# A change to a kernel

A Trainium2 kernel in raw Bass. Each change is traced through the code before it is run; then its result is given, and at the end why.

## The inputs

From the reference program:

~~~python
kernel_name = 'mk_adj_resnorm_d2_adj_r2_a4bab5'
_drawn_inputs = setup_inputs
def setup_inputs(seed: int=0):
    np.random.seed(seed)
    _w = jnp.asarray
    def _rec_inputs():
        import jax
        import jax.numpy as jnp
        _gk = jax.random.key(seed)
        x = -0.001003 + 1 * jax.random.normal(jax.random.fold_in(_gk, 1), (6144, 128), jnp.float32)
        _w = (1.0 + jnp.arange(6144, dtype=jnp.float32)) ** (-0.5)
        _w = _w / _w.mean()
        _pij = jnp.clip(0.000651042 * _w[:, None] * _w[None, :], 0.0, 1.0)
        _a = jax.random.uniform(jax.random.fold_in(_gk, 2), (6144, 6144)) < _pij
        adj = _a.astype(jnp.int32)
        return (x, adj)
    x, adj = _rec_inputs()
    def _L0_gnn_setup():
        import jax, jax.numpy as jnp
        import numpy as np
        M = 6144
        N = 6144
        D = 128
        TEMPERATURE = 0.07
        NEG_PAD = jnp.float32(-2 ** 32 + 1)
        key = jax.random.key(seed)
        k1, k2, k3, k4 = jax.random.split(key, 4)
        xx_anchor = jax.random.normal(k1, (M, D), dtype=jnp.float32)
        inp = jax.random.normal(k2, (N, D), dtype=jnp.float32)
        adj = (jax.random.uniform(k3, (M, N)) < 0.002).astype(jnp.int32)
        limit = jnp.sqrt(6.0 / (D + D)).astype(jnp.float32)
        weight = jax.random.uniform(k4, (D, D), minval=-limit, maxval=limit, dtype=jnp.float32)
        return {'xx_anchor': xx_anchor, 'input': inp, 'adj': adj, 'weight': weight}
    _L0_gnn_all = _L0_gnn_setup()
    _L0_gnn_in = {k: v for k, v in _L0_gnn_all.items() if k in ('input', 'weight')}
    del _L0_gnn_all
    def _L1_gnn_setup():
        import jax, jax.numpy as jnp
        import numpy as np
        N = 4096
        IN_F = 128
        OUT_F = 128
        ALPHA = 0.2
        NEG_INF = -9000000000000000.0
        key = jax.random.key(seed)
        k1, k2, k3, k4, k5 = jax.random.split(key, 5)
        mole_out = jax.random.normal(k1, (N, IN_F), dtype=jnp.float32)
        adj = jax.random.randint(k2, (N, N), 0, 2, dtype=jnp.int32)
        W = jax.random.normal(k3, (IN_F, OUT_F), dtype=jnp.float32) / np.sqrt(IN_F)
        a1 = jax.random.normal(k4, (OUT_F,), dtype=jnp.float32) / np.sqrt(2 * OUT_F)
        a2 = jax.random.normal(k5, (OUT_F,), dtype=jnp.float32) / np.sqrt(2 * OUT_F)
        return {'mole_out': mole_out, 'adj': adj, 'W': W, 'a1': a1, 'a2': a2}
    _L1_gnn_all = _L1_gnn_setup()
    _L1_gnn_in = {k: v for k, v in _L1_gnn_all.items() if k in ('W', 'a1', 'a2')}
    del _L1_gnn_all
    return {'x': x, 'adj': adj, 'L0_gnn_input': _L0_gnn_in['input'], 'L0_gnn_weight': _L0_gnn_in['weight'], 'L1_gnn_W': _L1_gnn_in['W'], 'L1_gnn_a1': _L1_gnn_in['a1'], 'L1_gnn_a2': _L1_gnn_in['a2']}
def setup_inputs(seed=0):
    import zlib
    import numpy as np
    out = dict(_drawn_inputs(seed))
    spreads = {}
    factors = {}
    for name, (base, spread) in spreads.items():
        noise = np.random.default_rng([zlib.crc32(name.encode()), seed]).standard_normal(out[name].shape)
        drawn = base * np.exp(spread * noise) if base else spread * noise
        out[name] = jnp.asarray(drawn.astype(out[name].dtype))
    for name, factor in factors.items():
        out[name] = (out[name] * factor).astype(out[name].dtype)
    return out
~~~

## The kernel

This version passes the check below. Parts that the changes do not touch are left out, as marked.

~~~python
import math
from contextlib import ExitStack
import concourse.bass as bass
from concourse import mybir
P = 128
CHUNK = 512
QUARTERS = 4
LAG = 3
PT_SLOTS = 4
PV_LAG = 2
MOVED = 4
PARTS = 8
PART_SLOTS = 4
Z_LEAD = 2
INP_CHUNKS = (1, 2, 3, 3, 3)
GW = 1024
P_SLOTS = 8
HI_SLOTS = 6
LO_SLOTS = 4
LO_LAG = 2
DVE_LOWS = (25, 28, 33, 38, 43)
DVE_LAG = 3
SPLITS = 29
LAST_PLAIN = (44, 45, 47)
HALVED = 6
TEMPERATURE = 0.07
SLOPE = 0.2
EPS = 1e-5
SPLIT_SCALE = 64.0
MASK_BIG = 2.0 ** 60
PROB_SHIFT = 14 * math.log(2.0)
ALU = mybir.AluOpType
ACT = mybir.ActivationFunctionType
AX_X = mybir.AxisListType.X
F32, F16, BF16, F32R = mybir.dt.float32, mybir.dt.float16, mybir.dt.bfloat16, mybir.dt.float32r
I32, U8, U16 = mybir.dt.int32, mybir.dt.uint8, mybir.dt.uint16
def build(nc, x, adj, inp, w0, w1, a1, a2, edge_rows, out):
    N, D = x.shape
    NB = N // P
    C = N // CHUNK
    QW = N // QUARTERS
    QC = C // QUARTERS
    PB = NB // PARTS
    BPC = CHUNK // P
    NSB = 4
    NPT = 2
    PAIRS = C // 2
    NG = N // GW
    GT = GW // P
    UB = PB // 2
    assert D == P and N == 12 * CHUNK and N % GW == 0
    EXP_SCALE = 1.0 / (TEMPERATURE * SPLIT_SCALE * SPLIT_SCALE)
    with ExitStack() as ctx:
        first = ctx.enter_context(ExitStack())
        def sb(name, shape, dt):
            return ctx.enter_context(nc.sbuf_tensor(name, shape, dt))
        def sem(name):
            return ctx.enter_context(nc.semaphore(name))
# ... lines 59 to 70 left out
        def sb0(name, shape, dt):
            return first.enter_context(nc.sbuf_tensor(name, shape, dt))
# ... lines 73 to 83 left out
        MW = MOVED * CHUNK
# ... lines 85 to 111 left out
        u_w, neg_w, v_w = (sb(name, [P, GT, P], F32) for name in ("u_w", "neg_w", "v_w"))
# ... lines 113 to 115 left out
        empty, den, inv = (sb(name, [P, GT], F32) for name in ("empty", "den", "inv"))
        stats8 = sb("stats8", [P, GT, 6], F32)
        moments8 = sb("moments8", [P, GT, 2], F32)
        ve8, rstd8, scaled8, nbias8 = (sb(name, [P, GT], F32) for name in ("ve8", "rstd8", "scaled8", "nbias8"))
        ps = ctx.enter_context(nc.psum_tensor("ps", [P, 8, CHUNK], F32))
        SCORE0, PT0, PV, MISC = 0, NSB, NSB + NPT, NSB + NPT + 1
        w0_sb, w0T, w1T = (x1_all[:, i, :] for i in range(3))
        def scores_bank(c):
            return ps[:, SCORE0 + c % NSB, :]
        def scores_pair(k):
            return ps[:, SCORE0 + 2 * (k % 2):SCORE0 + 2 * (k % 2) + 2, :].rearrange("p b w -> p (b w)")
        def row_pair(par, k):
            return rows[:, par * N + 2 * k * CHUNK:par * N + 2 * (k + 1) * CHUNK]
        def pairs_of(q):
            return ((q + 1) * QC + 1) // 2
        def row_chunk(par, c):
            return rows[:, par * N + c * CHUNK:par * N + (c + 1) * CHUNK]
        ACC0, R_ROW, EX0, OUT3 = 0, 4, 6, 7
        SPARE = EX0
        VALS_BANKS = (2, 3, SPARE)
        mean_ps = ps[:, OUT3, 3 * P:3 * P + 1]
        def vals1_ps(k):
            return ps[:, VALS_BANKS[k % len(VALS_BANKS)], 0:P]
        def split_of(n):
            return (n * 30) % NB < 30 and n not in DVE_LOWS
        def by_dve(g, n):
            return g > 0 and n in DVE_LOWS
        def dves_before(n):
            return sum(m < n for m in DVE_LOWS)
        def dves_until(g, n):
            return len(DVE_LOWS) * (g - 1) + dves_before(n) if g > 0 else 0
        def highs_until(g, n):
            return SPLITS * g + splits_before(n) + dves_until(g, n)
        def plains_until(g, n):
            return NB * g + n - highs_until(g, n)
        def split_in(g, n):
            return split_of(n) and not (g == NG - 1 and n in LAST_PLAIN)
        def highs_of(g):
            return [n for n in range(NB) if split_in(g, n) or by_dve(g, n)]
        def splits_before(n):
            return sum(split_of(m) for m in range(n))
        def acc_half(par, i):
            return ps[:, ACC0 + 2 * par + i, :]
        def out_place(q, k):
            par = q % 2
            if q < NG - 1:
                return (ACC0 + 2 * par, ACC0 + 2 * par + 1, OUT3)[k // 3], k % 3
            return (ACC0 + 2 * par + k // 4, k % 4) if k % 4 < 3 else (R_ROW + k // 4, 0)
        def out_tile(q, k):
            bank, i = out_place(q, k)
            return ps[:, bank, i * (P + 1):(i + 1) * (P + 1)]
        def low_done(eng, g, n):
            if by_dve(g, n):
                eng.wait_ge(dve_lo_set, dves_until(g, n) + 1)
            else:
                eng.wait_ge(lo_set, SPLITS * g + splits_before(n) + 1)
        def values_slot(n):
            return SPLITS + dves_before(n) if n in DVE_LOWS else splits_before(n)
        def h_rows(par):
            return ps[:, ACC0 + 2 * par:ACC0 + 2 * par + 2, :].rearrange("p b (k d) -> p (b k) d", d=P)
        ex_rows = ps[:, EX0:EX0 + 2, :].rearrange("p b (k d) -> p (b k) d", d=P)
        p1_ps = ps[:, EX0:EX0 + 2, :].rearrange("p b w -> p (b w)")
        units = [(q, 0, GT) for q in range(NG - 1)] + [(NG - 1, 0, GT // 2), (NG - 1, GT // 2, GT)]
        def units_of(g):
            return [w for w, unit in enumerate(units) if unit[0] == g]
        def units_until(g):
            return sum(unit[0] < g for unit in units)
        def pair_rows(of, t):
            return of.rearrange("(u p h) d -> u h p d", p=P, h=2)[t // 2, t % 2]
        weights_in = sem("weights_in")
        inp_in = [sem(f"inp_in{i}") for i in range(len(INP_CHUNKS))]
        adj_in = [sem(f"adj_in{q}") for q in range(QUARTERS)]
# ... lines 188 to 229 left out
        p1_set, p1_used = sem("p1_set"), sem("p1_used")
# ... lines 231 to 233 left out
        accT_set, out_done, half_done = sem("accT_set"), sem("out_done"), sem("half_done")
        last_vals_set = sem("last_vals_set")
        empty_set, den_set, inv1_set = sem("empty_set"), sem("den_set"), sem("inv1_set")
        u1w_set, h_set, hneg_set, ex_set = sem("u1w_set"), sem("h_set"), sem("hneg_set"), sem("ex_set")
        v1_set, v_set, stats8_set, moments8_set = sem("v1_set"), sem("v_set"), sem("stats8_set"), sem("moments8_set")
        ve8_set, rstd8_set, scaled8_set, nbias_set = sem("ve8_set"), sem("rstd8_set"), sem("scaled8_set"), sem("nbias_set")
        y_set, y_rest_set = sem("y_set"), sem("y_rest_set")
        y_out = [sem(f"y_out{i}") for i in range(2)]
        def after(eng, s, count):
            if not isinstance(count, int) or count > 0:
                eng.wait_ge(s, count)
        def edges_by_act(t, q):
            return t == 0 and q >= 2
        def edges_until(t, q):
            return QUARTERS * t + q + 1 - (2 if t > 0 else 0)
        def x_step(known):
            return 10 if known == 0 else 5
        def z_bank(c):
            return ps[:, (PV, MISC)[c % 2], :]
        TURNS = C - MOVED
        ATT_STEP = LAG + PV_LAG + MOVED
        def turn_of(t, c):
            return (1, c - LAG) if c >= LAG else (2, C - LAG + c)
        def turn_number(tile, bc):
            return TURNS * tile + bc - MOVED
        def attend_number(tile, bc):
            return C * tile + (bc - MOVED) % C
        def attend_of(t, c):
            off, i = (1, c - ATT_STEP) if c >= ATT_STEP else (2, C - ATT_STEP + c)
            return t - off, (i + MOVED) % C
        def movedT_loads(tile):
            return 32 * (tile // 2 + 1)
        def tiles(eng, body):
            for t in range(NB + 2):
                body(t, t % 2, t)
        def scores_of(known):
            return known is None or known < NB
        def turn_at(known, c):
            if known is None:
                return True
            off, bc = turn_of(known, c)
            return 0 <= known - off < NB and bc >= MOVED
        def ends_tile(known):
            return 2 <= known < NB + 2
        def inp_blocks(i):
            return slice(BPC * sum(INP_CHUNKS[:i]), BPC * sum(INP_CHUNKS[:i + 1]))
        def piece_of(c):
            return next(i for i in range(len(INP_CHUNKS)) if c < sum(INP_CHUNKS[:i + 1]))
        block = ctx.enter_context(nc.Block())
        @block.sync
        def _(sp):
            inp_rows = inp.rearrange("(b p) d -> p b d", p=P)
            def load_inp(i):
                blocks = inp_blocks(i)
                sp.dma_start(inp_sb[:, blocks, :], inp_rows[:, blocks, :]).then_inc(inp_in[i], 16)
            def load_first_adj(q):
                sp.dma_start(adj_sb[:, q, :], pair_rows(adj, 0)[:, q * QW:(q + 1) * QW]).then_inc(adj_in[q], 16)
# ... lines 291 to 304 left out
            def store_edges(t, q):
                if edges_by_act(t, q):
                    sp.wait_ge(first_edges_set, q - 1)
                else:
                    sp.wait_ge(edges_set, edges_until(t, q))
                sp.dma_start(pair_rows(edge_rows, t)[:, q * QW // 2:(q + 1) * QW // 2], edges[:, q, :]).then_inc(edges_out[q], 16)
            def load_xr(tile):
                after(sp, x1_set, tile - 1)
                sp.dma_start(xr[:, tile % 2, :], pair_rows(x, tile)).then_inc(xr_in[tile % 2], 16)
# ... lines 314 to 342 left out
            def move_group(g):
# ... lines 344 to 346 left out
                        sp.dma_start_transpose(edgesT[:, i % PART_SLOTS],
                                               edge_rows[g * GW:(g + 1) * GW, i * PB * P // 2:(i + 1) * PB * P // 2]
                                               ).then_inc(edgesT_in[i % PART_SLOTS], 16)
                if g > 0:
                    for w in units_of(g - 1):
                        q, lo, hi = units[w]
                        sp.wait_ge(y_set, w + 1)
                        after(sp, y_rest_set, w - (NG - 2))
                        sp.dma_start(out.rearrange("(u p h) d -> p u h d", p=P, h=2)[:, (GT * q + lo) // 2:(GT * q + hi) // 2],
                                     y_w[:, q % 2, lo:hi].rearrange("p (u h) d -> p u h d", h=2)).then_inc(y_out[q % 2], 16)
            for g in range(NG + 1):
                move_group(g)
            for i in range(2):
                sp.wait_ge(y_out[i], 16 * sum(unit[0] % 2 == i for unit in units))
        @block.gpsimd
        def _(pool):
            nc.gpsimd.memset(ident[:], 0.0).then_inc(const_set, 1)
            nc.gpsimd.memset(consts[:], -0.5).then_inc(const_set, 1)
            nc.gpsimd.memset(averager[:], 1.0 / P).then_inc(avg_set, 1)
            nc.gpsimd.memset(w1_c[:, P:P + 1], 1.0 / P).then_inc(avg_set, 1)
            pool.wait_ge(const_set, 2)
            nc.gpsimd.affine_select(out=ident[:], in_=ident[:], compare_op=ALU.not_equal, fill=1.0, base=0,
                                    pattern=[[-1, P]], channel_multiplier=1).then_inc(ident_set, 1)
            def vals_scale(c):
                b = slice(c * BPC, (c + 1) * BPC)
                pool.wait_ge(inp_turned, c + 1)
                nc.gpsimd.tensor_scalar(inp_sb[:, b, :], inp_sb[:, b, :], SPLIT_SCALE, 0.0, ALU.mult,
                                        ALU.add).then_inc(vals_scaled, 1)
            def vals_low(c):
                b = slice(c * BPC, (c + 1) * BPC)
                pool.wait_ge(vals_hi, c + 1)
                nc.gpsimd.tensor_tensor(vals[:, b, P:2 * P], inp_sb[:, b, :], vals[:, b, 0:P],
                                        ALU.subtract).then_inc(vals_lo, 1)
            def make_edges(t, q):
                after(pool, edges_out[q], 16 * t)
                pool.wait_ge(mask_set, QUARTERS * t + q + 1)
                nc.gpsimd.tensor_scalar(edge_bytes[:, q, :], neg_mask[:, q, :], 1.0 / MASK_BIG, 1.0, ALU.mult,
                                        ALU.add).then_inc(edges_set, 1)
            for c in range(4):
                vals_scale(c)
# ... lines 387 to 403 left out
            def score_cols(j):
                pool.wait_ge(x1_set, j + 1)
                x1 = x1_all[:, j, :]
                pool.wait_ge(wa_copied, 1)
                after(pool, s_set, j)
                nc.gpsimd.tensor_tensor(s_prod[:], x1.rearrange("p (a d) -> p a d", a=1).to_broadcast([P, 2, P]), wa_rep[:],
                                        ALU.mult).then_inc(s_prod_set, 1)
                if j == 0:
                    nc.gpsimd.tensor_copy(x1_total[:], x1).then_inc(total_set, 1)
                else:
                    pool.wait_ge(total_set, j)
                    nc.gpsimd.tensor_tensor(x1_total[:], x1_total[:], x1, ALU.add).then_inc(total_set, 1)
            def moved_low(tile, i):
                pool.wait_ge(moved_hi_set, MOVED * tile + i + 1)
                if tile == 0:
                    pool.wait_ge(vals_lo, MOVED)
                if tile >= 1:
                    pool.wait_ge(movedT_in[(tile - 1) % 2], movedT_loads(tile - 1))
                nc.gpsimd.tensor_tensor(moved_lo[:, i * CHUNK:(i + 1) * CHUNK], row_chunk(tile % 2, i),
                                        moved_hi[:, i * CHUNK:(i + 1) * CHUNK], ALU.subtract).then_inc(moved_lo_set, 1)
            def tile_rstd(t, par, known):
# ... lines 425 to 447 left out
                if t == NB + 1:
                    pool.wait_ge(ve_set, NB)
                    nc.gpsimd.tensor_tensor(small[:, 4:5], small[:, 3:4], consts[:, 0:1], ALU.pow).then_inc(rstd_set, 1)
                elif ends_tile(known):
                    tile = t - 2
                    pool.wait_ge(att_out, tile + 1)
                    pool.wait_ge(xr_in[par], 16 * (t // 2))
                    nc.gpsimd.tensor_tensor(xr[:, par, :], att[:, 0:P], xr[:, par, :], ALU.add).then_inc(u1_set, 1)
                    pool.wait_ge(u1_set, tile + 1)
                    nc.gpsimd.tensor_tensor(xr[:, par, :], att[:, P:2 * P], xr[:, par, :], ALU.add).then_inc(u_set, 1)
                    pool.wait_ge(ve_set, tile + 1)
                    nc.gpsimd.tensor_tensor(small[:, 4:5], small[:, 3:4], consts[:, 0:1], ALU.pow).then_inc(rstd_set, 1)
                    pool.wait_ge(rstd_set, tile + 1)
                    nc.gpsimd.tensor_scalar(x1_all[:, tile, :], xr[:, par, :], moments[:, 0:1], small[:, 4:5], ALU.subtract,
                                            ALU.mult).then_inc(x1_set, 1)
                    score_cols(tile)
            tiles(pool, tile_rstd)
            def low_part(g, n):
                m = highs_until(g, n)
                pool.wait_ge(hi_set, m + 1)
                after(pool, lo_used, m + 1 - LO_SLOTS)
                nc.gpsimd.tensor_tensor(p1_lo[:, m % LO_SLOTS, :], p1[:, (NB * g + n) % P_SLOTS, :],
                                        p1_hi[:, m % HI_SLOTS, :].bitcast(F32), ALU.subtract).then_inc(lo_set, 1)
            def rstd_of(w):
                q, lo, hi = units[w]
                column = slice(lo, hi)
                pool.wait_ge(moments8_set, w + 1)
                nc.gpsimd.tensor_scalar(ve8[:, column].rearrange("p (k a) -> p k a", a=1), moments8[:, column, 1:2], EPS, None,
                                        ALU.add).then_inc(ve8_set, 1)
                pool.wait_ge(ve8_set, w + 1)
                nc.gpsimd.tensor_tensor(rstd8[:, column], ve8[:, column], consts[:, column], ALU.pow).then_inc(rstd8_set, 1)
                pool.wait_ge(rstd8_set, w + 1)
                nc.gpsimd.tensor_tensor(scaled8[:, column].rearrange("p (k a) -> p k a", a=1), moments8[:, column, 0:1],
                                        rstd8[:, column].rearrange("p (k a) -> p k a", a=1), ALU.mult).then_inc(scaled8_set, 1)
            for g in range(NG + 1):
                for n in range(NB):
                    if g < NG and split_in(g, n):
                        low_part(g, n)
                    if g > 0 and n == 26:
                        for w in units_of(g - 1):
                            rstd_of(w)
        @block.tensor
        def _(pe):
# ... lines 491 to 493 left out
            def turn_w1():
                pe.wait_ge(weights_in, 48)
                nc.tensor.transpose(ps[:, PV, 3 * P:4 * P], w1_sb[:], ident[:]).then_inc(wT_turned, 1)
            def make_wa():
                pe.wait_ge(wT_copied, 1)
                for k in range(2):
                    nc.tensor.matmul(ps[:, PV, k * P:(k + 1) * P], a21[:, k:k + 1].to_broadcast([P, P]), w1T, start=True,
                                     stop=True)
                pe.wait_ge(avg_set, 2)
                nc.tensor.matmul(ps[:, PV, 2 * P:3 * P], averager[:], w1_sb[:], start=True, stop=True).then_inc(wa_made, 1)
            def turn_x(t, par):
                pe.wait_ge(xq_in, 16 * (t + 1))
                nc.tensor.transpose(ps[:, MISC, 0:P], xq[:], ident[:]).then_inc(x_turned, 1)
            def turn_inp(c):
                pe.wait_ge(inp_in[piece_of(c)], 16)
                after(pe, inpT_copied, c - 1)
                for b in range(BPC):
                    mm = nc.tensor.transpose(ps[:, PT0 + c % 2, b * P:(b + 1) * P],
                                             inp_sb[:, c * BPC + b, :], ident[:])
                mm.then_inc(inp_turned, 1)
            def make_z(c):
                pe.wait_ge(inpT_copied, c + 1)
                after(pe, z_lo, c - 1)
                nc.tensor.matmul(z_bank(c), w0T, row_chunk(1, c), start=True, stop=True).then_inc(z_made, 1)
# ... lines 518 to 589 left out
            def spread_r(g):
                for k in range(GT):
                    row = ps[:, R_ROW + k // 4, :].rearrange("p (u d h) -> p u h d", d=P, h=2)[:, k % 4 // 2, k % 2, :]
                    mm = nc.tensor.transpose(row, r_col[:, GT * g + k:GT * g + k + 1].to_broadcast([P, P]), ident[:])
                mm.then_inc(r_ready, 1)
            def low_products(g, n, halves=(0, 1)):
                m = highs_until(g, n)
                low_done(pe, g, n)
                for i in halves:
                    mm = nc.tensor.matmul(acc_half(g % 2, i), vals1_hi[:, values_slot(n), :],
                                          p1_lo[:, m % LO_SLOTS, i * CHUNK:(i + 1) * CHUNK], start=False,
                                          stop=(g < NG - 1 and n == highs_of(g)[-1]))
                if 1 in halves:
                    mm.then_inc(lo_used, 1)
            def products(g, n, halves=(0, 1)):
                if g == 0:
                    pe.wait_ge(vals1_set, n + 1)
                if split_in(g, n) or by_dve(g, n):
                    k = values_slot(n)
                    m = highs_until(g, n)
                    pe.wait_ge(hi_set, m + 1)
                    if g == 0:
                        pe.wait_ge(vals1_lo_set, k + 1)
                    if g == 1 and by_dve(g, n):
                        pe.wait_ge(late_lo_set, dves_before(n) + 1)
                    for v in (vals1_hi, vals1_lo):
                        for i in halves:
                            mm = nc.tensor.matmul(acc_half(g % 2, i), v[:, k, :],
                                                  p1_hi[:, m % HI_SLOTS, i * CHUNK:(i + 1) * CHUNK],
                                                  start=(n == 0 and v is vals1_hi), stop=False)
                    if 1 in halves:
                        mm.then_inc(hi_used, 1)
                else:
                    pe.wait_ge(p1_set, NB * g + n + 1)
                    if split_of(n):
                        pe.wait_ge(last_vals_set, len(LAST_PLAIN))
                    for i in halves:
                        mm = nc.tensor.matmul(acc_half(g % 2, i), vals1[:, n, :],
                                              p1[:, (NB * g + n) % P_SLOTS, i * CHUNK:(i + 1) * CHUNK],
                                              start=(n == 0), stop=(g == NG - 1 and n == NB - 1))
                    if n == NB - 1 and g == NG - 1:
                        mm.then_inc(half_done, 1)
                    elif 1 in halves:
                        mm.then_inc(p1_used, 1)
            def finish_unit(w):
                q, lo, hi = units[w]
                pe.wait_ge(accT_set, q + 1 if lo == 0 else q + 2)
                after(pe, v_set, w if q < NG - 1 else NG - 1)
                accT_pairs = accT[:].rearrange("d (u p h) -> d u h p", p=P, h=2)
                for k in range(lo, hi):
                    mm = nc.tensor.matmul(out_tile(q, k), accT_pairs[:, k // 2, k % 2, :], w1_c[:], start=True, stop=True)
                mm.then_inc(out_done, 1)
            def mean_of_wh():
                pe.wait_ge(total_set, NB - 1)
                nc.tensor.matmul(mean_ps, x1_total[:], averager[:, 0:1], start=True, stop=False)
                pe.wait_ge(x1_set, NB)
                nc.tensor.matmul(mean_ps, x1_all[:, NB - 1, :], averager[:, 0:1], start=False, stop=True).then_inc(mean_turned, 1)
                pe.wait_ge(mean_repd, 1)
                nc.tensor.matmul(ps[:, OUT3, P:2 * P], mean_rep[:], w1_c[:, 0:P], start=True, stop=True).then_inc(mean_made, 1)
# ... lines 649 to 653 left out
            for g in range(NG):
                after(pe, v1_set, g - 1)
                for n in range(NB if g < NG - 1 else NB - HALVED):
                    if n == NB - 3 and g < NG - 1:
                        pe.wait_ge(p1_set, NB * (g + 1))
                        spread_r(g + 1)
                    products(g, n)
# ... lines 661 to 672 left out
            for i in range(2):
                for n in range(NB - HALVED, NB):
                    if n == NB - 1:
                        for m in highs_of(NG - 1)[early:]:
                            low_products(NG - 1, m, (i,))
                    products(NG - 1, n, (i,))
                    if i == 1 and n == NB - HALVED + 2:
                        finish_unit(units_of(NG - 1)[0])
            finish_unit(units_of(NG - 1)[1])
        @block.scalar
        def _(act):
            act.wait_ge(w0_turned, 1)
            nc.scalar.copy(w0T, ps[:, PV, 0:P]).then_inc(w0_copied, 1)
            def inpT_out(c):
                act.wait_ge(inp_turned, c + 1)
                nc.scalar.copy(row_chunk(1, c), ps[:, PT0 + c % 2, :]).then_inc(inpT_copied, 1)
            def z_high(c):
                act.wait_ge(z_made, c + 1)
                nc.scalar.activation(zT[:, 0, c * CHUNK:(c + 1) * CHUNK], z_bank(c), ACT.Copy,
                                     scale=SPLIT_SCALE).then_inc(z_hi, 1)
            def vals_high(c):
                b = slice(c * BPC, (c + 1) * BPC)
                act.wait_ge(vals_scaled, c + 1)
                nc.scalar.copy(vals[:, b, 0:P], inp_sb[:, b, :]).then_inc(vals_hi, 1)
            def first_edges(q):
                act.wait_ge(mask_set, q + 1)
                nc.scalar.activation(edge_bytes[:, q, :], neg_mask[:, q, :], ACT.Copy, scale=1.0 / MASK_BIG,
                                     bias=1.0).then_inc(first_edges_set, 1)
            def xT_high(t, par):
                act.wait_ge(x_turned, t + 1)
                nc.scalar.activation(xT_hi[:, par, :], ps[:, MISC, 0:P], ACT.Copy, scale=SPLIT_SCALE).then_inc(xT_hi_set, 1)
            inpT_out(0)
            xT_high(0, 0)
# ... lines 706 to 709 left out
            def score_sums(j):
                act.wait_ge(s_prod_set, j + 1)
                for k in range(2):
                    op = nc.scalar.activation(s_prod[:, k, :], s_prod[:, k, :], ACT.Copy, accum_out=s_cols[:, k, j:j + 1])
                op.then_inc(s_set, 1)
            def tile_steps(t, par, known):
                for c in range(C):
# ... lines 717 to 725 left out
                    if c == ATT_STEP and ends_tile(known):
                        act.wait_ge(pv_done, C * (t - 1))
                        after(act, u_set, t - 2)
                        act.wait_ge(scaled_set, t - 1)
                        nc.scalar.activation(att[:], ps[:, PV, 0:2 * P], ACT.Copy, scale=small[:, 2:3]).then_inc(att_out, 1)
                    if turn_at(known, c):
                        off, bc = turn_of(t, c)
# ... lines 733 to 760 left out
            act.wait_ge(s1_clamped, 1)
            nc.scalar.activation(r_col[:], shifted[:, 1, :], ACT.Exp, scale=-(1.0 - SLOPE)).then_inc(r_set, 1)
            act.wait_ge(s2_shifted, 1)
            nc.scalar.activation(d_col[:], shifted[:, 0, :], ACT.Exp, scale=SLOPE).then_inc(d_set, 1)
            nc.scalar.activation(e_col[:], shifted[:, 0, :], ACT.Exp, scale=1.0 - SLOPE).then_inc(e_set, 1)
            act.wait_ge(d_set, 1)
            def make_vals1(n):
                k = splits_before(n)
                if split_of(n):
                    after(act, vals1_lo_set, k + 1 - len(VALS_BANKS))
                nc.scalar.activation(vals1_ps(k) if split_of(n) else vals1[:, n, :], x1_all[:, n, :], ACT.Identity,
                                     scale=d_col[:, n:n + 1], bias=d_col[:, n:n + 1]).then_inc(vals1_set, 1)
                if split_of(n):
                    act.wait_ge(vals1_set, n + 1)
                    nc.scalar.copy(vals1_hi[:, k, :], vals1_ps(k)).then_inc(vals1_hi_set, 1)
            def late_values(n):
                nc.scalar.copy(vals1_hi[:, values_slot(n), :], vals1[:, n, :]).then_inc(late_hi_set, 1)
            def copy_rows(g, n):
                act.wait_ge(p1_set, NB * g + n + 1)
                after(act, dve_lo_set, dves_until(g, n))
                act.wait_ge(v_set, g)
                nc.scalar.copy(p1_ps, p1[:, (NB * g + n) % P_SLOTS, :]).then_inc(p1_copied, 1)
            def high_part(g, n):
                m = highs_until(g, n)
                act.wait_ge(p1_set, NB * g + n + 1)
                after(act, hi_used, m + 1 - HI_SLOTS)
                if m >= HI_SLOTS:
                    low_done(act, *[(a, b) for a in range(g + 1) for b in highs_of(a)][m - HI_SLOTS])
                nc.scalar.copy(p1_hi[:, m % HI_SLOTS, :], p1[:, (NB * g + n) % P_SLOTS, :]).then_inc(hi_set, 1)
            def acc_half_out(i):
                act.wait_ge(half_done, i + 1)
                if i == 0:
                    after(act, out_done, units_until(NG - 1))
                nc.scalar.copy(accT[:, i * CHUNK:(i + 1) * CHUNK], acc_half((NG - 1) % 2, i)).then_inc(accT_set, 1)
            def acc_out(q):
                act.wait_ge(lo_used, highs_until(q + 1, 0))
                after(act, out_done, units_until(q))
                nc.scalar.copy(accT[:], ps[:, ACC0 + 2 * (q % 2):ACC0 + 2 * (q % 2) + 2, :].rearrange("p b w -> p (b w)")
                               ).then_inc(accT_set, 1)
            def elu_parts(w):
                q, lo, hi = units[w]
                h = h_rows(q % 2)
                act.wait_ge(u1w_set, w + 1)
                act.wait_ge(inv1_set, w + 1)
                for k in range(lo, hi):
                    op = nc.scalar.activation(h[:, k, :], u_w[:, k, :], ACT.Copy, scale=inv[:, k:k + 1])
                op.then_inc(h_set, 1)
                act.wait_ge(h_set, w + 1)
                after(act, ex_set, w if q < NG - 1 else NG - 1)
                nc.scalar.activation(neg_w[:, lo:hi, :], h[:, lo:hi, :], ACT.Relu, scale=-1.0).then_inc(hneg_set, 1)
                act.wait_ge(hneg_set, w + 1)
                after(act, v_set, w if q < NG - 1 else NG - 1)
                after(act, dve_lo_set, dves_until(q + 1, 0))
                nc.scalar.activation(ex_rows[:, lo:hi, :], neg_w[:, lo:hi, :], ACT.Exp, scale=-1.0).then_inc(ex_set, 1)
            def normalize(w):
                q, lo, hi = units[w]
                act.wait_ge(scaled8_set, w + 1)
                nc.scalar.activation(nbias8[:, lo:hi], scaled8[:, lo:hi], ACT.Copy, scale=-1.0).then_inc(nbias_set, 1)
                act.wait_ge(nbias_set, w + 1)
                if q >= 2:
                    act.wait_ge(y_out[q % 2], 16 * (q // 2))
                for k in range(lo, hi):
                    if q < NG - 1 or k % 2 == 0:
                        op = nc.scalar.activation(y_w[:, q % 2, k, :], v_w[:, k, :], ACT.Identity, scale=rstd8[:, k:k + 1],
                                                  bias=nbias8[:, k:k + 1])
                op.then_inc(y_set, 1)
            for n in range(4):
                make_vals1(n)
            for g in range(NG + 1):
                for n in range(NB):
# ... lines 831 to 841 left out
                                                 bias=d_col[:, m:m + 1]).then_inc(last_vals_set, 1)
                        act.wait_ge(vals1_set, NB)
                        for m in DVE_LOWS:
                            late_values(m)
                    if g > 0 and n == 14:
                        for i, w in enumerate(units_of(g - 1)):
                            if g == NG:
                                acc_half_out(i)
                            elu_parts(w)
                    if g > 0 and n == 30:
                        for w in units_of(g - 1):
                            normalize(w)
        @block.vector
        def _(dve):
            def weight_sums():
                dve.wait_ge(wa_made, 1)
                nc.vector.tensor_tensor(w1_c[:, 0:P], w1_sb[:], ps[:, PV, 2 * P:3 * P], ALU.subtract).then_inc(w1_centred, 1)
                nc.vector.tensor_copy(wa_rep[:].rearrange("p a d -> p (a d)"), ps[:, PV, 0:2 * P]).then_inc(wa_copied, 1)
            def z_low(c):
                dve.wait_ge(z_hi, c + 1)
                nc.vector.scalar_tensor_tensor(out=zT[:, 1, c * CHUNK:(c + 1) * CHUNK], in0=z_bank(c), scalar=SPLIT_SCALE,
                                               in1=zT[:, 0, c * CHUNK:(c + 1) * CHUNK], op0=ALU.mult,
                                               op1=ALU.subtract).then_inc(z_lo, 1)
            def xT_low(t, par):
                dve.wait_ge(xT_hi_set, t + 1)
                nc.vector.scalar_tensor_tensor(out=xT_lo[:, par, :], in0=ps[:, MISC, 0:P], scalar=SPLIT_SCALE,
                                               in1=xT_hi[:, par, :], op0=ALU.mult, op1=ALU.subtract).then_inc(xT_lo_set, 1)
            def make_mask(t, q, known):
                dve.wait_ge(adj_in[q], 16 * (t + 1))
                after(dve, masked, PAIRS * (t - 1) + pairs_of(q) if known != 0 else 0)
                if known != 0 and edges_by_act(t - 1, q):
                    dve.wait_ge(first_edges_set, q - 1)
                elif known != 0:
                    dve.wait_ge(edges_set, edges_until(t - 1, q))
                nc.vector.tensor_scalar(neg_mask[:, q, :], adj_sb[:, q, :], 0.0, -MASK_BIG, ALU.is_le,
                                        ALU.mult).then_inc(mask_set, 1)
            xT_low(0, 0)
            for c in range(Z_LEAD):
                z_low(c)
            make_mask(0, 0, 0)
            def tile_steps(t, par, known):
                for c in range(C):
# ... lines 884 to 886 left out
                    if scores_of(known) and c % 2 == 1:
# ... lines 888 to 897 left out
                        nc.vector.tensor_tensor_reduce(row_pair(par, k), scores_pair(k),
                                                       neg_mask_row[:, 2 * k * CHUNK:2 * (k + 1) * CHUNK], 1.0, -3.0e38,
                                                       ALU.add, ALU.max, part_max[:, k:k + 1]).then_inc(masked, 1)
                    if turn_at(known, c):
                        off, bc = turn_of(t, c)
# ... lines 903 to 970 left out
            def weights(g, n):
# ... lines 972 to 983 left out
                nc.vector.scalar_tensor_tensor(out=p1[:, (NB * g + n) % P_SLOTS, :],
                                               in0=ps[:, R_ROW:R_ROW + 2, :].rearrange("p b w -> p (b w)"),
                                               scalar=e_col[:, n:n + 1],
                                               in1=edgesT_bytes[:, part % PART_SLOTS, n % PB // 2, n % 2, :],
                                               op0=ALU.max, op1=ALU.mult).then_inc(p1_set, 1)
            def vals1_low(n):
                k = splits_before(n)
                dve.wait_ge(vals1_hi_set, k + 1)
                nc.vector.tensor_tensor(vals1_lo[:, k, :], vals1_ps(k), vals1_hi[:, k, :].bitcast(F32),
                                        ALU.subtract).then_inc(vals1_lo_set, 1)
            def late_values_low(n):
                dve.wait_ge(late_hi_set, dves_before(n) + 1)
                nc.vector.tensor_tensor(vals1_lo[:, values_slot(n), :], vals1[:, n, :],
                                        vals1_hi[:, values_slot(n), :].bitcast(F32), ALU.subtract).then_inc(late_lo_set, 1)
            def low_rows(g, n):
                m = highs_until(g, n)
                dve.wait_ge(p1_copied, dves_until(g, n) + 1)
                dve.wait_ge(hi_set, m + 1)
                after(dve, lo_used, m + 1 - LO_SLOTS)
                nc.vector.tensor_tensor(p1_lo[:, m % LO_SLOTS, :], p1_ps, p1_hi[:, m % HI_SLOTS, :].bitcast(F32),
                                        ALU.subtract).then_inc(dve_lo_set, 1)
            def mean_steps():
                dve.wait_ge(mean_turned, 1)
                nc.vector.tensor_scalar(mean_rep[:], mean_ps.to_broadcast([P, P]), 1.0 / NB, None, ALU.mult).then_inc(mean_repd, 1)
                dve.wait_ge(mean_made, 1)
                nc.vector.tensor_copy(mean_wh[:], ps[:, OUT3, P:2 * P]).then_inc(mean_set, 1)
                dve.wait_ge(mean_set, 1)
            def denominators(w):
                q, lo, hi = units[w]
                starts = [a for a in range(lo, hi) if a == lo or out_place(q, a)[1] == 0]
                runs = list(zip(starts, starts[1:] + [hi]))
                dve.wait_ge(out_done, w + 1)
                def den_of(a, b):
                    bank, i = out_place(q, a)
                    return ps[:, bank, i * (P + 1):(i + b - a) * (P + 1)].rearrange("p (k d) -> p k d", d=P + 1)[:, :, P:P + 1]
                for a, b in runs:
                    op = nc.vector.tensor_scalar(empty[:, a:b].rearrange("p (k a) -> p k a", a=1), den_of(a, b), 0.0, None,
                                                 ALU.is_equal)
                op.then_inc(empty_set, 1)
                dve.wait_ge(empty_set, w + 1)
                for a, b in runs:
                    op = nc.vector.tensor_tensor(den[:, a:b].rearrange("p (k a) -> p k a", a=1), den_of(a, b),
                                                 empty[:, a:b].rearrange("p (k a) -> p k a", a=1), ALU.add)
                op.then_inc(den_set, 1)
            def numerators(w):
                q, lo, hi = units[w]
                dve.wait_ge(den_set, w + 1)
                nc.vector.reciprocal(inv[:, lo:hi], den[:, lo:hi]).then_inc(inv1_set, 1)
                for k in range(lo, hi):
                    op = nc.vector.scalar_tensor_tensor(out=u_w[:, k, :], in0=mean_wh[:], scalar=empty[:, k:k + 1],
                                                        in1=out_tile(q, k)[:, 0:P], op0=ALU.mult, op1=ALU.add)
                op.then_inc(u1w_set, 1)
            def sum_up(w):
                q, lo, hi = units[w]
                dve.wait_ge(hneg_set, w + 1)
                if q >= 1:
                    dve.wait_ge(y_set, w if q < NG - 1 else NG - 1)
                nc.vector.scalar_tensor_tensor(out=v_w[:, lo:hi, :], in0=h_rows(q % 2)[:, lo:hi, :], scalar=0.0,
                                               in1=x1_all[:, GT * q + lo:GT * q + hi, :], op0=ALU.max,
                                               op1=ALU.add).then_inc(v1_set, 1)
                dve.wait_ge(ex_set, w + 1)
                dve.wait_ge(v1_set, w + 1)
                nc.vector.tensor_tensor(v_w[:, lo:hi, :], ex_rows[:, lo:hi, :], v_w[:, lo:hi, :], ALU.add).then_inc(v_set, 1)
            def statistics(w):
                q, lo, hi = units[w]
                dve.wait_ge(v_set, w + 1)
                for k in range(lo, hi):
                    op = nc.vector.bn_stats(stats8[:, k, :], v_w[:, k, :])
                op.then_inc(stats8_set, 1)
                dve.wait_ge(stats8_set, w + 1)
                for k in range(lo, hi):
                    op = nc.vector.bn_aggr(moments8[:, k, :], stats8[:, k, :])
                op.then_inc(moments8_set, 1)
            def normalize_rest(w):
                q, lo, hi = units[w]
                dve.wait_ge(rstd8_set, w + 1)
                if w == units_of(NG - 1)[0]:
                    dve.wait_ge(y_out[q % 2], 16 * (q // 2))
                for k in range(lo + 1, hi, 2):
                    op = nc.vector.tensor_scalar(y_w[:, q % 2, k, :], v_w[:, k, :], moments8[:, k, 0:1], rstd8[:, k:k + 1],
                                                 ALU.subtract, ALU.mult)
                op.then_inc(y_rest_set, 1)
            for g in range(NG):
                for n in range(NB):
                    weights(g, n)
# ... lines 1069 to 1080 left out
                                denominators(w)
                                numerators(w)
                            if n == 20:
                                sum_up(w)
                            if n == 26:
                                statistics(w)
            first_half, second_half = units_of(NG - 1)
            denominators(first_half)
            numerators(first_half)
            sum_up(first_half)
            denominators(second_half)
            numerators(second_half)
            statistics(first_half)
            sum_up(second_half)
            statistics(second_half)
            for w in units_of(NG - 1):
                normalize_rest(w)
def kernel(x, adj, L0_gnn_input, L0_gnn_weight, L1_gnn_W, L1_gnn_a1, L1_gnn_a2):
    import numpy as np
    import concourse.bacc as bacc
    from concourse.bass_utils import run_bass_kernel_spmd
    nc = bacc.Bacc("TRN2", target_bir_lowering=False, num_devices=1)
    given = {"x": x, "adj": adj, "inp": L0_gnn_input, "w0": L0_gnn_weight, "w1": L1_gnn_W, "a1": L1_gnn_a1,
             "a2": L1_gnn_a2}
    arrays = {name: np.ascontiguousarray(a) for name, a in given.items()}
    aps = [nc.dram_tensor(name, a.shape, mybir.dt.from_np(a.dtype), kind="ExternalInput").ap()
           for name, a in arrays.items()]
    out = nc.dram_tensor("out", arrays["x"].shape, F32, kind="ExternalOutput").ap()
    edge_rows = nc.dram_tensor("edge_rows", (arrays["adj"].shape[0], arrays["adj"].shape[1] // 2), U16, kind="Internal").ap()
    build(nc, *aps, edge_rows, out)
    result = run_bass_kernel_spmd(nc, [arrays], core_ids=[0])
    return result.results[0]["out"]
~~~

## The check

Each version is built for the chip and then run in the instruction-level simulator with its race detector on. The run must end, and the outputs must be finite and agree with the reference within bounds. A version can fail by a data race, a semaphore race, a deadlock, NaN or inf, wrong values, a read of memory that it has not written, or a refusal by the build. The simulator fills memory that was never written with NaN and refuses most reads of bytes that still belong to an earlier tile.

## Change 1, to the kernel above

~~~diff
--- before.py
+++ after.py
@@ -175,9 +175,10 @@
             return ps[:, ACC0 + 2 * par:ACC0 + 2 * par + 2, :].rearrange("p b (k d) -> p (b k) d", d=P)
         ex_rows = ps[:, EX0:EX0 + 2, :].rearrange("p b (k d) -> p (b k) d", d=P)
         p1_ps = ps[:, EX0:EX0 + 2, :].rearrange("p b w -> p (b w)")
-        units = [(q, 0, GT) for q in range(NG - 1)] + [(NG - 1, 0, GT // 2), (NG - 1, GT // 2, GT)]
+        units = [(q, 0, GT) for q in range(NG - 1)] + [(NG - 1, k, k + 2) for k in range(0, GT, 2)]
         def units_of(g):
             return [w for w, unit in enumerate(units) if unit[0] == g]
+        LAST_UNIT = len(units) - 1
         def units_until(g):
             return sum(unit[0] < g for unit in units)
         def pair_rows(of, t):
@@ -350,7 +351,8 @@
                 if g > 0:
                     for w in units_of(g - 1):
                         q, lo, hi = units[w]
-                        sp.wait_ge(y_set, w + 1)
+                        if w < LAST_UNIT:
+                            sp.wait_ge(y_set, w + 1)
                         after(sp, y_rest_set, w - (NG - 2))
                         sp.dma_start(out.rearrange("(u p h) d -> p u h d", p=P, h=2)[:, (GT * q + lo) // 2:(GT * q + hi) // 2],
                                      y_w[:, q % 2, lo:hi].rearrange("p (u h) d -> p u h d", h=2)).then_inc(y_out[q % 2], 16)
@@ -476,9 +478,10 @@
                                         ALU.add).then_inc(ve8_set, 1)
                 pool.wait_ge(ve8_set, w + 1)
                 nc.gpsimd.tensor_tensor(rstd8[:, column], ve8[:, column], consts[:, column], ALU.pow).then_inc(rstd8_set, 1)
-                pool.wait_ge(rstd8_set, w + 1)
-                nc.gpsimd.tensor_tensor(scaled8[:, column].rearrange("p (k a) -> p k a", a=1), moments8[:, column, 0:1],
-                                        rstd8[:, column].rearrange("p (k a) -> p k a", a=1), ALU.mult).then_inc(scaled8_set, 1)
+                if w < LAST_UNIT:
+                    pool.wait_ge(rstd8_set, w + 1)
+                    nc.gpsimd.tensor_tensor(scaled8[:, column].rearrange("p (k a) -> p k a", a=1), moments8[:, column, 0:1],
+                                            rstd8[:, column].rearrange("p (k a) -> p k a", a=1), ALU.mult).then_inc(scaled8_set, 1)
             for g in range(NG + 1):
                 for n in range(NB):
                     if g < NG and split_in(g, n):
@@ -633,7 +636,7 @@
                         mm.then_inc(p1_used, 1)
             def finish_unit(w):
                 q, lo, hi = units[w]
-                pe.wait_ge(accT_set, q + 1 if lo == 0 else q + 2)
+                pe.wait_ge(accT_set, q + 1 if lo < GT // 2 else q + 2)
                 after(pe, v_set, w if q < NG - 1 else NG - 1)
                 accT_pairs = accT[:].rearrange("d (u p h) -> d u h p", p=P, h=2)
                 for k in range(lo, hi):
@@ -677,8 +680,10 @@
                             low_products(NG - 1, m, (i,))
                     products(NG - 1, n, (i,))
                     if i == 1 and n == NB - HALVED + 2:
-                        finish_unit(units_of(NG - 1)[0])
-            finish_unit(units_of(NG - 1)[1])
+                        for w in units_of(NG - 1)[:2]:
+                            finish_unit(w)
+            for w in units_of(NG - 1)[2:]:
+                finish_unit(w)
         @block.scalar
         def _(act):
             act.wait_ge(w0_turned, 1)
@@ -845,12 +850,13 @@
                             late_values(m)
                     if g > 0 and n == 14:
                         for i, w in enumerate(units_of(g - 1)):
-                            if g == NG:
-                                acc_half_out(i)
+                            if g == NG and i % 2 == 0:
+                                acc_half_out(i // 2)
                             elu_parts(w)
                     if g > 0 and n == 30:
                         for w in units_of(g - 1):
-                            normalize(w)
+                            if w < LAST_UNIT:
+                                normalize(w)
         @block.vector
         def _(dve):
             def weight_sums():
@@ -1059,7 +1065,7 @@
                 dve.wait_ge(rstd8_set, w + 1)
                 if w == units_of(NG - 1)[0]:
                     dve.wait_ge(y_out[q % 2], 16 * (q // 2))
-                for k in range(lo + 1, hi, 2):
+                for k in range(lo if w == LAST_UNIT else lo + 1, hi, 1 if w == LAST_UNIT else 2):
                     op = nc.vector.tensor_scalar(y_w[:, q % 2, k, :], v_w[:, k, :], moments8[:, k, 0:1], rstd8[:, k:k + 1],
                                                  ALU.subtract, ALU.mult)
                 op.then_inc(y_rest_set, 1)
@@ -1084,15 +1090,20 @@
                                 sum_up(w)
                             if n == 26:
                                 statistics(w)
-            first_half, second_half = units_of(NG - 1)
-            denominators(first_half)
-            numerators(first_half)
-            sum_up(first_half)
-            denominators(second_half)
-            numerators(second_half)
-            statistics(first_half)
-            sum_up(second_half)
-            statistics(second_half)
+            one, two, three, four = units_of(NG - 1)
+            for w in (one, two):
+                denominators(w)
+                numerators(w)
+            sum_up(one)
+            statistics(one)
+            sum_up(two)
+            for w in (three, four):
+                denominators(w)
+                numerators(w)
+            statistics(two)
+            for w in (three, four):
+                sum_up(w)
+                statistics(w)
             for w in units_of(NG - 1):
                 normalize_rest(w)
 def kernel(x, adj, L0_gnn_input, L0_gnn_weight, L1_gnn_W, L1_gnn_a1, L1_gnn_a2):
~~~

### Trace

1. The hunks in order, with N=6144, NG=6, GT=8, NB=48.
 - `units`: indices 0..4 are whole groups. The last group becomes 5:(5,0,2), 6:(5,2,4), 7:(5,4,6), 8:(5,6,8). `LAST_UNIT`=8.
 - Sync stores: no `y_set` wait for w=8.
 - Pool `rstd_of`: `scaled8` is not made for w=8.
 - `finish_unit`: `accT_set` target by `lo < GT // 2`.
 - PE tail: two units at i=1, n=44, and two after the loop.
 - ACT: `acc_half_out(i // 2)` before units 5 and 7; no `normalize(8)`.
 - DVE: `normalize_rest(8)` covers k=6 and 7; new order for the last four units.

2. Stores first. ACT runs `normalize` for w=0..7, so `y_set` ends at 8. Sync waits for 6, 7 and 8 at w=5, 6, 7. For w=8 only `y_rest_set` is awaited, with target 8-4=4. Targets for 5..8 are 1, 2, 3, 4, and `normalize_rest` increments in that order. Does the last store miss a row? `range(6, 8, 1)` writes both rows on DVE, and each earlier pair has its even row from ACT and its odd row from DVE. Rows are complete. The final `y_out[1]` target is 16*(1+1+4)=96, which equals the six DMAs issued on it.

3. Removed `scaled8` for w=8: its sole printed reader is `normalize`, skipped for w=8. `normalize_rest(8)` awaits `rstd8_set` >= 9. Pool increments that semaphore for all nine units, and `moments8_set` >= 9 comes before it. Both scalar operands are written.

4. Accumulator halves. `accT_set` gets 5 from `acc_out(0..4)`, then 6 and 7. Units 5 and 6 (lo=0, 2) wait for 6; units 7 and 8 (lo=4, 6) wait for 7. Tiles k=0..3 use `accT_pairs[:, 0..1, ...]`, which are accT columns 0..511, half 0. Tiles 4..7 use half 1. `half_done` reaches 1 at i=0, n=47 and 2 at i=1, n=47, matching `acc_half_out(0)` and `(1)`.

5. Can the new order deadlock? ACT runs acc half 0, elu 5, elu 6, acc half 1, elu 7, elu 8. Elu 6 needs `u1w_set` and `inv1_set` at 7, given by DVE's first loop over `(one, two)`, which needs `out_done` at 7. PE posts that at n=44, i=1, needing only `accT_set` 6 and `v_set` 5. DVE then runs `sum_up(one)`, needing `hneg_set` 6 and `ex_set` 6 from elu 5, and `y_set` 5 from `normalize(4)`. `sum_up(two)` needs elu 6. Denominators of unit 7 need `out_done` 8, so acc half 1, which ACT does right after elu 6. No cycle appears. `v1_set`, `v_set` and `moments8_set` are incremented in unit order.

6. Space and places of the out tiles. For q=5, par=1: `out_place` gives k=0,1,2 to bank 2 at columns 0, 129, 258; k=3 to bank 4; k=4,5,6 to bank 3; k=7 to bank 5. `h_rows(1)` spans banks 2 and 3, with k=0..3 in bank 2 at 128k. `ex_rows` has k=0..3 in bank 6 and k=4..7 in bank 7.
 Do bytes clash? Elu 5 writes h columns 0..255 of bank 2. Tile 2 of unit 6 starts at 258, so they are disjoint. Tile 1 reaches 257, but `numerators(5)` has read it before `u1w_set` becomes 6. Elu 6 writes 256..511 after `numerators(6)`. Bytes are safe. Bank 3 repeats this for units 7 and 8.

7. Are the banks safe? Before the change, unit 5 held k=0..3 (out banks 2 and 4, h bank 2, ex bank 6) and unit 6 held k=4..7 (banks 3 and 5, h bank 3, ex bank 7). The two units shared no bank. Now units 5 and 6 share bank 2 and bank 6; units 7 and 8 share 3 and 7.
 PE against DVE: `for w in units_of(NG - 1)[:2]: finish_unit(w)`. Unit 5 ends with `mm.then_inc(out_done, 1)`, making 6. Unit 6 awaits only `accT_set` 6 and `v_set` 5, both already met, and its first matmul writes tile 2 in bank 2. DVE, released by `dve.wait_ge(out_done, w + 1)` with w=5, reads `den_of` in bank 2, columns 128 and 257, and then both tiles in `numerators(5)`. No wait holds the PE write until those reads end, or the reads until `out_done` is 7.

8. Would timing or column separation excuse this? The Trainium skill, page "PSUM — Partial Sum Buffer", says that two engines accessing one bank and 32-partition quadrant at once raise a collision even at disjoint columns, and that guarding must go by bank, not by address. Both accesses span all 128 partitions. The matmuls of unit 6 stand directly behind those of unit 5 on the PE queue, while the DVE reads start from the semaphore of unit 5's last matmul. Overlap is thus possible, and likely.

9. ACT against DVE. After `numerators(5)` posts `u1w_set` 6, ACT writes `h[:, k, :]` for k=0,1 in bank 2. DVE goes straight to `denominators(6)`, whose `out_done` 7 comes from PE, and reads tile 2 in bank 2. No wait relates these. Later, `sum_up(5)` reads h in bank 2 and `ex_rows` in bank 6, while elu 6 writes h 2..3 in bank 2 and `ex_rows` 2..3 in bank 6. None of its waits, `u1w_set` 7, `inv1_set` 7 and `v_set` 5 among them, covers `sum_up(5)`. Units 7 and 8 repeat it in banks 3 and 7: after the loop PE issues both in a row.

10. Does the printed passing code overlap accesses in one bank anywhere comparable? `vals1_ps` rotates over banks 2, 3 and 6 with one tile each; `copy_rows` waits for `v_set` before using banks 6 and 7; `turn_inp` alternates banks. These places keep engines apart by bank or by a wait. The use of PV around `turn_w1` is partly left out, so nothing is drawn from it.

11. Remaining check: `y_out[1]` >= 32 is awaited by ACT at units 5, 6 and 7 and by DVE at unit 5. Groups 1 and 3 supply it. The unit-5 store waits for `y_set` 6 and `y_rest_set` 1, so it comes after both engines' first wait; ACT's later waits are already satisfied. No ambiguity arises.

12. Weighing: counts, values and progress hold. The first fault met is the PE write of tile 2 in bank 2 (unit 6) beside the DVE read of bank 2 for unit 5, followed by the ACT and DVE pairs on banks 2 and 6. The forecast is a PSUM bank conflict reported as a data race. What remains uncertain is whether the detector judges by bank or only by overlapping bytes, since the bytes are disjoint.

Verdict before the run: it fails with a data race (chance of passing: 35 in 100).

### Result

The version failed with a data race.

~~~text
PsumBankConflict: PSUM bank conflict (core 0): DVE READ(ps) and the earlier PE WRITE(ps) both use PSUM bank 2, partitions 0-31, and nothing orders them: the earlier instruction is PE instruction #9433 and engine DVE is only synchronized with PE instructions through #9432.
Prior Instruction I-15736 :  PE Matmult wait:S[v_set]>=5 out=[dt.float32@ps_set+1282:[[4096, 128], [1, 129]]] in=[dt.float32@w1_c_set:[[129, 128], [1, 129]], dt.float32@accT_set+256:[[1024, 128], [2, 128]]] start_tensor_calc=True stop_tensor_calc=True tile_size=(128, 128) tile_position=(0, 0) 
Current Instruction I-24626 : DVE TensorScalarPtr wait:S[out_done]>=6 out=[dt.float32@empty_set:[[8, 128], [1, 2]]] in=[dt.float32@ps_set+1152:[[4096, 128], [129, 2]], 0] op0=AluOpType.is_equal reverse0=False op1=AluOpType.bypass reverse1=False apply_transpose=False is_tensor_scalar_addr=False is_scalar_tensor_tensor=False is_tensor_tensor_scan=False negate_second_output=False  update:S[empty_set]++1
~~~

## Trying a fix

Step 7 found it. The earlier PE write starts at `ps_set+1282`, tile 2 of unit 6; the DVE read at `ps_set+1152`, waiting on `out_done` 6, is unit 5's. Repair: separate banks per unit, which also mends step 9's pairs without the delay extra waits would impose.

~~~diff
--- before.py
+++ after.py
@@ -161,5 +161,5 @@
             if q < NG - 1:
                 return (ACC0 + 2 * par, ACC0 + 2 * par + 1, OUT3)[k // 3], k % 3
-            return (ACC0 + 2 * par + k // 4, k % 4) if k % 4 < 3 else (R_ROW + k // 4, 0)
+            return LAST_BANKS[k // 2][0], k % 2
         def out_tile(q, k):
             bank, i = out_place(q, k)
@@ -175,4 +175,10 @@
             return ps[:, ACC0 + 2 * par:ACC0 + 2 * par + 2, :].rearrange("p b (k d) -> p (b k) d", d=P)
         ex_rows = ps[:, EX0:EX0 + 2, :].rearrange("p b (k d) -> p (b k) d", d=P)
+        LAST_BANKS = ((ACC0 + 2, EX0), (ACC0, R_ROW), (ACC0 + 3, EX0 + 1), (ACC0 + 1, R_ROW + 1))
+        def unit_rows(w):
+            q, lo, hi = units[w]
+            if q < NG - 1:
+                return h_rows(q % 2)[:, lo:hi, :], ex_rows[:, lo:hi, :]
+            return tuple(ps[:, b, 0:(hi - lo) * P].rearrange("p (k d) -> p k d", d=P) for b in LAST_BANKS[lo // 2])
         p1_ps = ps[:, EX0:EX0 + 2, :].rearrange("p b w -> p (b w)")
         units = [(q, 0, GT) for q in range(NG - 1)] + [(NG - 1, k, k + 2) for k in range(0, GT, 2)]
@@ -805,17 +811,17 @@
             def elu_parts(w):
                 q, lo, hi = units[w]
-                h = h_rows(q % 2)
+                h, ex = unit_rows(w)
                 act.wait_ge(u1w_set, w + 1)
                 act.wait_ge(inv1_set, w + 1)
                 for k in range(lo, hi):
-                    op = nc.scalar.activation(h[:, k, :], u_w[:, k, :], ACT.Copy, scale=inv[:, k:k + 1])
+                    op = nc.scalar.activation(h[:, k - lo, :], u_w[:, k, :], ACT.Copy, scale=inv[:, k:k + 1])
                 op.then_inc(h_set, 1)
                 act.wait_ge(h_set, w + 1)
                 after(act, ex_set, w if q < NG - 1 else NG - 1)
-                nc.scalar.activation(neg_w[:, lo:hi, :], h[:, lo:hi, :], ACT.Relu, scale=-1.0).then_inc(hneg_set, 1)
+                nc.scalar.activation(neg_w[:, lo:hi, :], h, ACT.Relu, scale=-1.0).then_inc(hneg_set, 1)
                 act.wait_ge(hneg_set, w + 1)
                 after(act, v_set, w if q < NG - 1 else NG - 1)
                 after(act, dve_lo_set, dves_until(q + 1, 0))
-                nc.scalar.activation(ex_rows[:, lo:hi, :], neg_w[:, lo:hi, :], ACT.Exp, scale=-1.0).then_inc(ex_set, 1)
+                nc.scalar.activation(ex, neg_w[:, lo:hi, :], ACT.Exp, scale=-1.0).then_inc(ex_set, 1)
             def normalize(w):
                 q, lo, hi = units[w]
@@ -1042,13 +1048,14 @@
             def sum_up(w):
                 q, lo, hi = units[w]
+                h, ex = unit_rows(w)
                 dve.wait_ge(hneg_set, w + 1)
                 if q >= 1:
                     dve.wait_ge(y_set, w if q < NG - 1 else NG - 1)
-                nc.vector.scalar_tensor_tensor(out=v_w[:, lo:hi, :], in0=h_rows(q % 2)[:, lo:hi, :], scalar=0.0,
+                nc.vector.scalar_tensor_tensor(out=v_w[:, lo:hi, :], in0=h, scalar=0.0,
                                                in1=x1_all[:, GT * q + lo:GT * q + hi, :], op0=ALU.max,
                                                op1=ALU.add).then_inc(v1_set, 1)
                 dve.wait_ge(ex_set, w + 1)
                 dve.wait_ge(v1_set, w + 1)
-                nc.vector.tensor_tensor(v_w[:, lo:hi, :], ex_rows[:, lo:hi, :], v_w[:, lo:hi, :], ALU.add).then_inc(v_set, 1)
+                nc.vector.tensor_tensor(v_w[:, lo:hi, :], ex, v_w[:, lo:hi, :], ALU.add).then_inc(v_set, 1)
             def statistics(w):
                 q, lo, hi = units[w]
~~~

Units 5 to 8 take bank pairs (2, 6), (0, 4), (3, 7) and (1, 5), so no two share a bank. Banks 0 and 1 are free once `v_set` is 5; banks 4 and 5 follow the last `weights` through `out_done` and `u1w_set`. Two output tiles use 258 of 512 columns. The new risk is a left-out user of banks 0, 1, 4 or 5 late in the last group, which appears unlikely. Chance of passing: 88 in 100.

The patched version passed the check.

The run confirms that with one pair of banks per unit the check finds no conflict and the values agree; the patched version was not run on a chip. The patch cures the fault by separating the banks and adds no wait. It keeps the four units and their overlap, but takes all eight banks at the tail. Whether a left-out line uses banks 0, 1, 4 or 5 late in the last group is not shown; the pass shows only that the check finds no unordered use of them there.

## Why change 1 failed

The deciding rule is the one in the Trainium skill's PSUM page: two engines in one bank and quadrant at once conflict even on disjoint columns, so unless ordering such as a wait keeps them apart they need separate banks or separate quadrants. Before the change the last two units had separate banks, and PE's writes for unit 6 had a wait behind DVE's reads for unit 5 as well: `accT_set` 7, which unit 6 awaited, came from `acc_half_out(1)`, which ACT ran after `elu_parts(5)` and so after `numerators(5)`. The change put units 5 and 6 in one bank and let unit 6 start on `accT_set` 6. By the same page, an overlap in time on trn2 raises `PSUM_COLLISION` and can return wrong data, so the failing version's result could be wrong on a chip.

The trace in hindsight. The forecast was right. Step 7 decided it: it named the very pair in the message. The result settles the doubt in step 12: the checker judges by bank, since the two accesses share no byte. The second fault, step 9 (ACT against DVE in banks 2, 3, 6 and 7), was not reported by the failing run, which stopped first; it follows from the waits, and the patched version removes it by giving each unit its own bank for h and another for the exponentials. Steps 4 and 5 assume calls of `acc_out` whose lines are left out, but the verdict does not rest on them.

To carry over. When a unit of work is cut finer so that engines overlap on neighbouring pieces, list the PSUM banks of each new piece, tiles and intermediates alike, and check that two engines working on pieces in flight together share no bank within one 32-partition quadrant unless a wait orders them.
